# Filler matrix products on the TensorEngine throughout the expert phase

A Trainium2 kernel in raw Bass, reviewed for correctness before it was run.

## The reference

~~~python
import numpy as np
import jax
import jax.numpy as jnp
def _softmax(x, axis=-1):
    return jax.nn.softmax(x, axis=axis)
def _gelu(x):
    return jax.nn.gelu(x, approximate=True)
def _silu(x):
    return jax.nn.silu(x)
def _sigmoid(x):
    return jax.nn.sigmoid(x)
def _layernorm(x, axis=-1, eps=1e-05):
    m = jnp.mean(x, axis=axis, keepdims=True)
    v = jnp.var(x, axis=axis, keepdims=True)
    return (x - m) / jnp.sqrt(v + eps)
def _scatter_add(tgt, idx, src, axis=0):
    return tgt.at[idx].add(src)
def _segment_sum(src, seg, n):
    return jax.ops.segment_sum(src, seg, n)
kernel_name = 'mk_conv_attn_hybrid_d2_conv_nchw128_r2_43427f'
def setup_inputs(seed: int=0):
    np.random.seed(seed)
    _w = jnp.asarray
    def _rec_inputs():
        import jax
        import jax.numpy as jnp
        _gk = jax.random.key(seed)
        x = -0.0005207 + 1.001 * jax.random.normal(jax.random.fold_in(_gk, 1), (16, 64, 32, 32), jnp.float32)
        return x
    x = _rec_inputs()
    def _L0_conv_setup():
        import jax, jax.numpy as jnp
        import numpy as np
        B, FEAT, H, W = (16, 32, 32, 32)
        def _shift_right_w(a):
            return jnp.pad(a, ((0, 0), (0, 0), (0, 0), (1, 0)))[:, :, :, :-1]
        def _shift_left_w(a):
            return jnp.pad(a, ((0, 0), (0, 0), (0, 0), (0, 1)))[:, :, :, 1:]
        def _shift_down_h(a):
            return jnp.pad(a, ((0, 0), (0, 0), (1, 0), (0, 0)))[:, :, :-1, :]
        def _s2s(hprev, w, b, wshift):
            hw = wshift(hprev)
            hd = _shift_down_h(hw)
            return jnp.einsum('bchw,oc->bohw', hd, w[:, :, 0]) + jnp.einsum('bchw,oc->bohw', hw, w[:, :, 1]) + b[None, :, None, None]
        def _forward(x, w_i2s, w_left, b_left, w_right, b_right, w_skip, b_skip):
            b_, c2, h_, w_ = x.shape
            f = c2 // 2
            hmap = jnp.einsum('bchw,oc->bohw', x, w_i2s)
            left_h = hmap
            right_h = hmap
            zeros = jnp.zeros((b_, f, h_, w_), x.dtype)
            def step(carry, _):
                lc, lh, rc, rh = carry
                pre = jax.nn.sigmoid(_s2s(lh, w_left, b_left, _shift_right_w) + left_h)
                o, fg, ig, g = jnp.split(pre, 4, axis=1)
                lc = fg * lc + ig * g
                lh = o * jnp.tanh(lc)
                pre = jax.nn.sigmoid(_s2s(rh, w_right, b_right, _shift_left_w) + right_h)
                o, fg, ig, g = jnp.split(pre, 4, axis=1)
                rc = fg * rc + ig * g
                rh = o * jnp.tanh(rc)
                return ((lc, lh, rc, rh), None)
            (lc, lh, rc, rh), _ = jax.lax.scan(step, (zeros, zeros, zeros, zeros), None, length=h_)
            rh = _shift_down_h(rh)
            out_h = lh + rh
            skip = jnp.einsum('bchw,oc->bohw', out_h, w_skip) + b_skip[None, :, None, None]
            return x + skip
        key = jax.random.key(seed)
        ks = jax.random.split(key, 8)
        s = 0.05
        return {'x': jax.random.normal(ks[0], (B, 2 * FEAT, H, W), jnp.float32), 'w_i2s': jax.random.normal(ks[1], (4 * FEAT, 2 * FEAT), jnp.float32) * s, 'w_left': jax.random.normal(ks[2], (4 * FEAT, FEAT, 2), jnp.float32) * s, 'b_left': jax.random.normal(ks[3], (4 * FEAT,), jnp.float32) * s, 'w_right': jax.random.normal(ks[4], (4 * FEAT, FEAT, 2), jnp.float32) * s, 'b_right': jax.random.normal(ks[5], (4 * FEAT,), jnp.float32) * s, 'w_skip': jax.random.normal(ks[6], (2 * FEAT, FEAT), jnp.float32) * s, 'b_skip': jax.random.normal(ks[7], (2 * FEAT,), jnp.float32) * s}
    _L0_conv_all = _L0_conv_setup()
    _L0_conv_in = {k: v for k, v in _L0_conv_all.items() if k in ('w_i2s', 'w_left', 'b_left', 'w_right', 'b_right', 'w_skip', 'b_skip')}
    del _L0_conv_all
    def _L1_attn_setup():
        import jax, jax.numpy as jnp
        import numpy as np
        BATCH, LENGTH = (4, 256)
        D_MODEL, D_STATE, EXPAND = (64, 128, 2)
        D_INNER = EXPAND * D_MODEL
        key = jax.random.key(seed)
        ks = jax.random.split(key, 8)
        x = jax.random.normal(ks[0], (BATCH, LENGTH, D_MODEL), jnp.float32)
        W_in = jax.random.normal(ks[1], (D_MODEL, 2 * D_INNER), jnp.float32) / np.float32(np.sqrt(D_MODEL))
        W_delta = jax.random.normal(ks[2], (D_INNER, D_INNER), jnp.float32) * np.float32(0.005)
        W_B = jax.random.normal(ks[3], (D_INNER, D_STATE), jnp.float32) / np.float32(np.sqrt(D_INNER))
        W_C = jax.random.normal(ks[4], (D_INNER, D_INNER), jnp.float32) / np.float32(np.sqrt(D_INNER))
        W_out = jax.random.normal(ks[5], (D_INNER, D_MODEL), jnp.float32) / np.float32(np.sqrt(D_INNER))
        A = jax.random.normal(ks[6], (D_INNER, D_STATE), jnp.float32) * np.float32(0.02)
        D = jnp.ones((D_INNER,), jnp.float32)
        return dict(x=x, W_in=W_in, W_delta=W_delta, W_B=W_B, W_C=W_C, W_out=W_out, A=A, D=D)
    _L1_attn_all = _L1_attn_setup()
    _L1_attn_in = {k: v for k, v in _L1_attn_all.items() if k in ('W_in', 'W_delta', 'W_B', 'W_C', 'W_out', 'A', 'D')}
    del _L1_attn_all
    def _L1_ffn_setup():
        import jax, jax.numpy as jnp
        import numpy as np
        B, S, D, E, H, O, K = (256, 1024, 64, 32, 256, 64, 8)
        key = jax.random.key(seed)
        k0, k1, k2, k3 = jax.random.split(key, 4)
        x = jax.random.normal(k0, (B, S, D), dtype=jnp.float32)
        gate_w = jax.random.normal(k1, (E, D), dtype=jnp.float32) * (1.0 / np.sqrt(D))
        gate_b = jnp.zeros((E,), dtype=jnp.float32)
        weight1 = jax.random.uniform(k2, (E, D + 1, H), dtype=jnp.float32, minval=-1.0, maxval=1.0) * (1.0 / np.sqrt(D + 1))
        weight2 = jax.random.uniform(k3, (E, H + 1, O), dtype=jnp.float32, minval=-1.0, maxval=1.0) * (1.0 / np.sqrt(H + 1))
        return {'x': x, 'gate_w': gate_w, 'gate_b': gate_b, 'weight1': weight1, 'weight2': weight2}
    _L1_ffn_all = _L1_ffn_setup()
    _L1_ffn_in = {k: v for k, v in _L1_ffn_all.items() if k in ('gate_w', 'gate_b', 'weight1', 'weight2')}
    del _L1_ffn_all
    return {'x': x, 'L0_conv_w_i2s': _L0_conv_in['w_i2s'], 'L0_conv_w_left': _L0_conv_in['w_left'], 'L0_conv_b_left': _L0_conv_in['b_left'], 'L0_conv_w_right': _L0_conv_in['w_right'], 'L0_conv_b_right': _L0_conv_in['b_right'], 'L0_conv_w_skip': _L0_conv_in['w_skip'], 'L0_conv_b_skip': _L0_conv_in['b_skip'], 'L1_attn_W_in': _L1_attn_in['W_in'], 'L1_attn_W_delta': _L1_attn_in['W_delta'], 'L1_attn_W_B': _L1_attn_in['W_B'], 'L1_attn_W_C': _L1_attn_in['W_C'], 'L1_attn_W_out': _L1_attn_in['W_out'], 'L1_attn_A': _L1_attn_in['A'], 'L1_attn_D': _L1_attn_in['D'], 'L1_ffn_gate_w': _L1_ffn_in['gate_w'], 'L1_ffn_gate_b': _L1_ffn_in['gate_b'], 'L1_ffn_weight1': _L1_ffn_in['weight1'], 'L1_ffn_weight2': _L1_ffn_in['weight2']}
def reference(x, L0_conv_w_i2s, L0_conv_w_left, L0_conv_b_left, L0_conv_w_right, L0_conv_b_right, L0_conv_w_skip, L0_conv_b_skip, L1_attn_W_in, L1_attn_W_delta, L1_attn_W_B, L1_attn_W_C, L1_attn_W_out, L1_attn_A, L1_attn_D, L1_ffn_gate_w, L1_ffn_gate_b, L1_ffn_weight1, L1_ffn_weight2):
    import jax
    import jax.numpy as jnp
    def _L0_conv_ref(x, w_i2s, w_left, b_left, w_right, b_right, w_skip, b_skip):
        import jax, jax.numpy as jnp
        import numpy as np
        B, FEAT, H, W = (16, 32, 32, 32)
        def _shift_right_w(a):
            return jnp.pad(a, ((0, 0), (0, 0), (0, 0), (1, 0)))[:, :, :, :-1]
        def _shift_left_w(a):
            return jnp.pad(a, ((0, 0), (0, 0), (0, 0), (0, 1)))[:, :, :, 1:]
        def _shift_down_h(a):
            return jnp.pad(a, ((0, 0), (0, 0), (1, 0), (0, 0)))[:, :, :-1, :]
        def _s2s(hprev, w, b, wshift):
            hw = wshift(hprev)
            hd = _shift_down_h(hw)
            return jnp.einsum('bchw,oc->bohw', hd, w[:, :, 0]) + jnp.einsum('bchw,oc->bohw', hw, w[:, :, 1]) + b[None, :, None, None]
        def _forward(x, w_i2s, w_left, b_left, w_right, b_right, w_skip, b_skip):
            b_, c2, h_, w_ = x.shape
            f = c2 // 2
            hmap = jnp.einsum('bchw,oc->bohw', x, w_i2s)
            left_h = hmap
            right_h = hmap
            zeros = jnp.zeros((b_, f, h_, w_), x.dtype)
            def step(carry, _):
                lc, lh, rc, rh = carry
                pre = jax.nn.sigmoid(_s2s(lh, w_left, b_left, _shift_right_w) + left_h)
                o, fg, ig, g = jnp.split(pre, 4, axis=1)
                lc = fg * lc + ig * g
                lh = o * jnp.tanh(lc)
                pre = jax.nn.sigmoid(_s2s(rh, w_right, b_right, _shift_left_w) + right_h)
                o, fg, ig, g = jnp.split(pre, 4, axis=1)
                rc = fg * rc + ig * g
                rh = o * jnp.tanh(rc)
                return ((lc, lh, rc, rh), None)
            (lc, lh, rc, rh), _ = jax.lax.scan(step, (zeros, zeros, zeros, zeros), None, length=h_)
            rh = _shift_down_h(rh)
            out_h = lh + rh
            skip = jnp.einsum('bchw,oc->bohw', out_h, w_skip) + b_skip[None, :, None, None]
            return x + skip
        return _forward(x, w_i2s, w_left, b_left, w_right, b_right, w_skip, b_skip)
    def _L1_attn_ref(x, W_in, W_delta, W_B, W_C, W_out, A, D):
        import jax, jax.numpy as jnp
        import numpy as np
        BATCH, LENGTH = (4, 256)
        D_MODEL, D_STATE, EXPAND = (64, 128, 2)
        D_INNER = EXPAND * D_MODEL
        x_proj = x @ W_in
        xs, z = jnp.split(x_proj, 2, axis=-1)
        delta = xs @ W_delta
        Bv = xs @ W_B
        Cv = xs @ W_C
        deltaA = jnp.exp(jnp.einsum('bld,dn->bldn', delta, A))
        deltaB = jnp.einsum('bld,bln->bldn', delta, Bv)
        def step(state, inp):
            dA_i, dB_i, x_i, C_i = inp
            state = dA_i * state + dB_i * x_i[:, None, :]
            y = jnp.einsum('bdn,bn->bd', state, C_i)
            return (state, y)
        init = jnp.zeros((x.shape[0], D_INNER, D_STATE), xs.dtype)
        inps = (jnp.moveaxis(deltaA, 1, 0), jnp.moveaxis(deltaB, 1, 0), jnp.moveaxis(xs, 1, 0), jnp.moveaxis(Cv, 1, 0))
        _, ys = jax.lax.scan(step, init, inps)
        y = jnp.moveaxis(ys, 0, 1)
        y = y * jax.nn.silu(z)
        return y @ W_out
    def _L1_ffn_ref(x, gate_w, gate_b, weight1, weight2):
        import jax, jax.numpy as jnp
        import numpy as np
        B, S, D, E, H, O, K = (256, 1024, 64, 32, 256, 64, 8)
        Bn, Sn, Dn = x.shape
        logits = jnp.einsum('bsd,ed->bse', x, gate_w) + gate_b
        probs = jax.nn.softmax(logits, axis=1)
        vals, idx = jax.lax.top_k(probs.transpose(0, 2, 1), K)
        topv = vals.transpose(0, 2, 1)
        topi = idx.transpose(0, 2, 1)
        flat_idx = topi.reshape(Bn, K * E)
        gathered = jnp.take_along_axis(x, flat_idx[:, :, None], axis=1)
        gathered = gathered.reshape(Bn, K, E, Dn)
        pooled = jnp.einsum('bked,bke->bed', gathered, topv)
        ones = jnp.ones((E, Bn, 1), dtype=x.dtype)
        h = jnp.concatenate([pooled.transpose(1, 0, 2), ones], axis=-1)
        h = jax.nn.gelu(jnp.einsum('ebd,edh->ebh', h, weight1), approximate=False)
        h = jnp.concatenate([h, ones], axis=-1)
        out = jnp.einsum('ebh,eho->ebo', h, weight2)
        out = out.transpose(1, 0, 2)
        weighted = jnp.einsum('beo,bke->bkeo', out, topv).reshape(Bn, K * E, O)
        outputs = jnp.zeros((Bn, Sn, O), dtype=x.dtype)
        outputs = outputs.at[jnp.arange(Bn)[:, None], flat_idx].add(weighted)
        return outputs
    def _gn(v, G=32, eps=1e-05):
        B_, C_, H_, W_ = v.shape
        g = v.reshape(B_, G, C_ // G, H_, W_)
        m = jnp.mean(g, axis=(2, 3, 4), keepdims=True)
        s = jnp.var(g, axis=(2, 3, 4), keepdims=True)
        return ((g - m) / jnp.sqrt(s + eps)).reshape(v.shape)
    def _ln_c(v, eps=1e-06):
        m = jnp.mean(v, axis=1, keepdims=True)
        s = jnp.var(v, axis=1, keepdims=True)
        return (v - m) / jnp.sqrt(s + eps)
    def _ln_t(v, eps=1e-05):
        m = jnp.mean(v, axis=-1, keepdims=True)
        s = jnp.var(v, axis=-1, keepdims=True)
        return (v - m) / jnp.sqrt(s + eps)
    def _to_tokens(v):
        B_, C_, H_, W_ = v.shape
        return v.reshape(B_, C_, H_ * W_).transpose(0, 2, 1)
    def _from_tokens(t, like):
        B_, C_, H_, W_ = like.shape
        return t.transpose(0, 2, 1).reshape(B_, C_, H_, W_)
    x = _L0_conv_ref(x, L0_conv_w_i2s, L0_conv_w_left, L0_conv_b_left, L0_conv_w_right, L0_conv_b_right, L0_conv_w_skip, L0_conv_b_skip)
    t = _to_tokens(x)
    t = t + _L1_attn_ref(_ln_t(t), L1_attn_W_in, L1_attn_W_delta, L1_attn_W_B, L1_attn_W_C, L1_attn_W_out, L1_attn_A, L1_attn_D)
    t = t + _L1_ffn_ref(_ln_t(t), L1_ffn_gate_w, L1_ffn_gate_b, L1_ffn_weight1, L1_ffn_weight2)
    x = _from_tokens(t, x)
    return x
_drawn_inputs = setup_inputs
def setup_inputs(seed=0):
    import zlib
    import numpy as np
    out = dict(_drawn_inputs(seed))
    spreads = {'L1_attn_D': (1.0, 0.2), 'L1_ffn_gate_b': (0.0, 0.1)}
    factors = {'L0_conv_b_left': 4.25,
     'L0_conv_b_right': 4.522,
     'L1_ffn_gate_w': 8.0,
     'L1_ffn_weight1': 8.0,
     'L1_ffn_weight2': 8.0}
    for name, (base, spread) in spreads.items():
        noise = np.random.default_rng([zlib.crc32(name.encode()), seed]).standard_normal(out[name].shape)
        drawn = base * np.exp(spread * noise) if base else spread * noise
        out[name] = jnp.asarray(drawn.astype(out[name].dtype))
    for name, factor in factors.items():
        out[name] = (out[name] * factor).astype(out[name].dtype)
    return out
~~~

## The kernel before

This version passed the check below.

Parts that the change does not touch are left out, as marked.

~~~python
from contextlib import ExitStack
import concourse.bass as bass
from concourse import mybir
F32 = mybir.dt.float32
BF16 = mybir.dt.bfloat16
ALU = mybir.AluOpType
ACT = mybir.ActivationFunctionType
AX = mybir.AxisListType
BATCH = 16
CH = 64
SIDE = 32
LEN = SIDE * SIDE
FEAT = CH // 2
STEPS = SIDE
INNER = 128
STATE = 128
EXPERTS = 32
TOPK = 8
HIDDEN = 256
BANK = 512
DMA = 16
START = 16
OUT_RING = 4
GROUP = 4
PITCH = SIDE + 1
IMG = SIDE * PITCH
MARGIN = 2
RW = MARGIN + IMG + 2
GATE_RING = 4
STREAMS = 4
ROUNDS = BATCH // (2 * GROUP)
CHUNKS = LEN // BANK
CROWS = BANK // SIDE
CIMG = CROWS * PITCH
class Semaphores:
    def __init__(self, nc, ctx, phase):
        self.nc, self.ctx, self.phase, self.made = nc, ctx, phase, []
    def __call__(self, name):
        self.made.append(self.ctx.enter_context(self.nc.semaphore(f"{self.phase}_{name}")))
        return self.made[-1]
def conv_phase(nc, x_pad, w_left, w_right, bias_left, bias_right, w_skip_left, w_skip_right, b_skip, x1_dram):
    with ExitStack() as ctx:
        def sb(name, shape, dt=F32):
            return ctx.enter_context(nc.sbuf_tensor(name, shape, dt))
# ... lines 45 to 57 left out
        pre = [ctx.enter_context(nc.psum_tensor(f"pre{c}", [128, 4, BANK], F32)) for c in range(CHUNKS)]
# ... lines 59 to 72 left out
        SLOTS = STREAMS * CHUNKS
        SKIPS = 2 * GROUP * CHUNKS
# ... lines 75 to 78 left out
        MOVES = 2 * GROUP
# ... lines 80 to 109 left out
        def _(pe):
            pe.wait_ge(weights_in, START + 7 * DMA)
            with pe.Fori(0, ROUNDS) as r:
                pe.wait_ge(state_zeroed, START + (r + 1) * 2)
                pe.sem_inc(passed, 1)
                with pe.Fori(0, STEPS) as t:
                    for s in range(STREAMS):
                        pe.wait_ge(rows_in[s], START + (r * STEPS + t) * MOVES * DMA)
                        pe.wait_ge(x_in[s], START + (r + 1) * DMA)
                        for c in range(CHUNKS):
                            k = s * CHUNKS + c
                            pe.wait_ge(gates_ready, START + (r * STEPS + t) * SLOTS + k - CHUNKS + 1)
                            for g in range(4):
                                for q in range(GROUP):
                                    mm = pe.matmul(pre[c][32 * q:32 * q + 32, g, :],
                                                   weights[side(s)][:, 32 * g:32 * g + 32],
                                                   image(rows[s][:, q, :], MARGIN + CIMG * c),
                                                   start=True, stop=True)
                            mm.then_inc(pre_ready, 1)
                pe.wait_ge(gates_ready, START + (r + 1) * STEPS * SLOTS)
                for k in range(SKIPS):
# ... lines 131 to 137 left out
                    pe.matmul(out, skip_w[0][:, :], image(rows[h][:, q, :], MARGIN + 1 + CIMG * c),
                              start=True, stop=False)
                    pe.matmul(out, skip_w[1][:, :], image(rows[2 + h][:, q, :], MARGIN - 1 + CIMG * c),
                              start=False, stop=True).then_inc(skip_ready, 1)
        def slot(r, t, k):
            return START + (r * STEPS + t) * SLOTS + k + 1
        def steps(eng, r, first, body):
            first(0)
            with eng.Fori(0, STEPS - 1) as t:
                for k in range(SLOTS):
                    body(t, k, True)
            for k in range(SLOTS):
                body(STEPS - 1, k, k + 1 < SLOTS)
# ... lines 151 to 248 left out
SPLITS = 3
PAIRS = BATCH * CHUNKS
TERMS = 8
FOLD = 4
WIDTH = INNER // FOLD
TILES = BANK // 128
# ... lines 255 to 268 left out
def gate_phase(nc, y_dram, z_dram, x1_dram, w_out, mean_w, identity, gate_w, gate_b, x2_dram, normed_dram, logit_dram):
    def scratch(name, shape, dt=F32):
        return nc.dram_tensor(name, shape, dt, kind="Internal").ap()
# ... lines 272 to 280 left out
HEADS = 16
GROUPS = INNER // HEADS
SPAN = 64
CPB = LEN // SPAN
UPB = CPB * GROUPS
REACH = 32
PER_SHEET = 2 * REACH
SHEETS = CPB // 2
BLOCK = 128 // TERMS
BLOCKS = SPAN // BLOCK
QUAD = 4
QUARTERS = HEADS // QUAD
RING = 4
SCAN0 = 64
def build_scan(nc, x1_dram, w_in, w_delta, w_b, w_c, mean_w, z_dram, readout_dram, a_t, identity, rates_dram, steps_dram,
               tokens_dram, decays_dram, y_dram):
    with ExitStack() as ctx:
        def sb(name, shape, dt=F32):
            return ctx.enter_context(nc.sbuf_tensor(name, shape, dt))
        sem = Semaphores(nc, ctx, "scan")
        SETS = 2
        NQ = SPAN // QUAD
# ... lines 303 to 312 left out
        y_sb = [sb(f"y_sb{i}", [128, QUAD, INNER]) for i in range(2)]
        ident = sb("s_ident", [128, 128])
        rate_t = sb("rate_t", [STATE, INNER])
        rate = sb("rate", [INNER, STATE])
# ... lines 317 to 319 left out
        enter_ps = [ctx.enter_context(nc.psum_tensor(f"enter_ps{i}", [STATE, HEADS, SPAN], F32)) for i in range(2)]
        rate_ps = [ctx.enter_context(nc.psum_tensor(f"rate_ps{h}", [STATE, HEADS // 2, SPAN], F32)) for h in range(2)]
        y_ps = ctx.enter_context(nc.psum_tensor("y_ps", [128, BANK], F32))
        work_ps = ctx.enter_context(nc.psum_tensor("stage_ps", [128, BANK], F32))
# ... lines 324 to 375 left out
        MEAN, VARIANCE, OWN, RATES, READOUT, STEPS_OF, OWN_TOKENS, ENTERS, Z = range(9)
        STAGES = ((MEAN, 0), (VARIANCE, 0), (OWN, 0), (OWN, 1), (RATES, 0), (RATES, 1), (READOUT, 0), (READOUT, 1),
                  (STEPS_OF, 0), (OWN_TOKENS, 0), (ENTERS, 0), (STEPS_OF, 1), (OWN_TOKENS, 1), (ENTERS, 1), (Z, 0), (Z, 1))
        SPLIT = [n for n, (kind, c) in enumerate(STAGES) if kind in (RATES, STEPS_OF, ENTERS)]
        PART_STORES = (SPLITS, SPLITS, SPLITS, 1, SPLITS, 1)
# ... lines 381 to 398 left out
        def _(sp):
# ... lines 400 to 453 left out
            sp.dma_start(rate_t[:, :], a_t).then_inc(consts_in, DMA)
            sp.dma_start(ident[:, :], identity).then_inc(consts_in, DMA)
            sp.wait_ge(rate3, SCAN0 + 1)
            for a in range(SPLITS):
# ... lines 458 to 524 left out
        def _(pe):
            pe.wait_ge(consts_in, SCAN0 + 2 * DMA)
            pe.wait_ge(y_zeroed, SCAN0 + 1)
            pe.transpose(y_ps[:, 0:128], rate_t[:, :], ident[:, :]).then_inc(turned, 1)
            pe.wait_ge(weights_in, SCAN0 + (6 + CHUNKS) * DMA)
            pe.wait_ge(by_place_set, SCAN0 + 1)
            def fill(b, n):
# ... lines 532 to 536 left out
                if kind == MEAN:
                    pe.wait_ge(x_in, SCAN0 + (b + 1) * CHUNKS * DMA)
                    mm = pe.matmul(work_ps[:, :], wmean[:, :], px[:, :], start=True, stop=True)
                elif kind == VARIANCE:
                    pe.wait_ge(square_ready, SCAN0 + b + 1)
                    pe.sem_inc(passed, 1)
                    for k in range(TILES):
                        mm = pe.matmul(work_ps[:, CHUNKS * k:CHUNKS * k + CHUNKS], square[:, 128 * k:128 * k + 128],
                                       wmean[:, ::CH], start=True, stop=True)
                    mm.then_inc(var_ready, 1)
                    return
                elif kind in (OWN, Z):
                    pe.wait_ge(normed_ready, SCAN0 + b + 1)
                    at = 0 if kind == OWN else INNER
                    mm = pe.matmul(work_ps[:, :], win[:, c, at:at + INNER], normed[:, :], start=True, stop=True)
                elif kind in (RATES, READOUT):
                    mm = pe.matmul(work_ps[:, :], (by_place if kind == RATES else wc)[:, :], xs[:, c, :], start=True, stop=True)
                else:
                    for k in range(TILES):
                        mm = pe.matmul(work_ps[:, 128 * k:128 * k + 128], xs[:, c, 128 * k:128 * k + 128],
                                       wtok[:, kind - STEPS_OF, :], start=True, stop=True)
                mm.then_inc(filled, 1)
            def fill_inverse(b, n):
                if STAGES[n][0] == VARIANCE:
                    pe.wait_ge(inverse_ready, SCAN0 + b + 1)
                    pe.sem_inc(passed, 1)
                    for k in range(TILES):
                        for c in range(CHUNKS):
                            mm = pe.matmul(work_ps[CH * c:CH * c + CH, 128 * k:128 * k + 128],
                                           inverse[:, k, c:c + 1].broadcast_to([128, CH]), ident[:, :], start=True, stop=True)
                    mm.then_inc(filled, 1)
            for n in range(len(STAGES)):
# ... lines 569 to 573 left out
            def exponents(b, c, g):
# ... lines 575 to 577 left out
                for h in range(2):
                    pe.wait_ge(decay_ready, halves_to(b, c) + g * 2 + h - 1)
                    for q in range(2):
                        mm = pe.matmul(rate_ps[h][:, QUAD * q:QUAD * q + QUAD, :], decays[:, g, 2 * h + q, :],
                                       wide[s][:, g, :, :], start=True, stop=True)
                    mm.then_inc(rate_ready, 1)
            def enters(b, c, g, i):
# ... lines 585 to 589 left out
                for k in range(BLOCKS):
                    for h in range(2):
                        d, half = HEADS * g + HEADS // 2 * h, HEADS // 2
                        out = enter_ps[i][:, half * h:half * h + half, BLOCK * k:BLOCK * k + BLOCK]
                        mm = pe.matmul(out.rearrange("p h l -> p l h"), tokens[s][:, k, :],
                                       steps[s][:, k, :, d:d + half], start=True, stop=True)
                mm.then_inc(enter_ready, 1)
            def first_steps(b, c):
# ... lines 598 to 601 left out
                pe.wait_ge(at_first_ready, firsts_to(b, c))
                pe.matmul(work_ps[:, 0:INNER], tokens[s][:, 0, :], steps[s][:, 0, 0, :], start=True, stop=True
                          ).then_inc(first_filled, 1)
            def contract(b, c, g):
# ... lines 606 to 746 left out
        def _(pool):
# ... lines 748 to 755 left out
            LATE = GROUPS
# ... lines 757 to 859 left out
def build_gate(nc, y_dram, z_dram, x1_dram, w_out, mean_w, identity, gate_w, gate_b, x2_dram, normed_dram, logit_dram):
    TOKENS = 2 * SPAN
    PIECES = ((0, 4, TOKENS), (4, 4, TOKENS))
    with ExitStack() as ctx:
        def sb(name, shape, dt=F32):
            return ctx.enter_context(nc.sbuf_tensor(name, shape, dt))
        def ps(name, rows=128):
            return ctx.enter_context(nc.psum_tensor(name, [rows, BANK], F32))
        sem = Semaphores(nc, ctx, "gate")
        wout, wmean, ident = sb("wout", [INNER, CH]), sb("g_wmean", [128, 128]), sb("g_ident", [128, 128])
        wgate, bgate = sb("wgate", [128, CHUNKS, EXPERTS]), sb("bgate", [CHUNKS * EXPERTS, 1])
        eps = sb("g_eps", [128, 1])
# ... lines 872 to 894 left out
        LOADS = 2 + CHUNKS
# ... lines 896 to 898 left out
        def _(sp):
            for s in sem.made:
                sp.sem_inc(s, START)
            for d, s in ((wout, w_out), (wmean, mean_w), (ident, identity), (bgate, gate_b)):
                sp.dma_start(d[:, :], s).then_inc(weights_in, DMA)
            sp.dma_start(wgate[:, :, :], gate_w).then_inc(weights_in, DMA)
# ... lines 905 to 930 left out
        def _(pe):
            pe.wait_ge(weights_in, START + 5 * DMA)
            pe.wait_ge(placed, START + 1)
            def turn_y(b, i, turn):
                pe.wait_ge(loaded[i], START + (turn + 1) * LOADS * DMA)
                for n, (first, sheets, tokens) in enumerate(PIECES):
                    pe.wait_ge(gated_ready, START + b * len(PIECES))
                    for k in range(sheets):
                        mm = pe.matmul(turned_ps[n][:, tokens * k:tokens * k + tokens], y[i][:, first + k, :],
                                       place[:, :], start=True, stop=True)
                    mm.then_inc(turned, 1)
            def project_out(b, i, turn):
                pe.wait_ge(x2_ready, START + b)
                for c in range(CHUNKS):
                    pe.wait_ge(gated_ready, START + b * len(PIECES) + c + 1)
                    pe.sem_inc(passed, 1)
                    mm = pe.matmul(out_ps[CH * c:CH * c + CH, :], wout[:, :], gated[:, BANK * c:BANK * c + BANK],
                                   start=True, stop=True)
                mm.then_inc(out_ready, 1)
            def mean(b, i, turn):
                pe.wait_ge(x2_ready, START + b + 1)
                pe.wait_ge(centred_ready, START + b)
                pe.matmul(mean_ps[:, :], wmean[:, :], x2[i][:, :], start=True, stop=True).then_inc(mean_ready, 1)
            def variance(b, i, turn):
                pe.wait_ge(square_ready, START + b + 1)
                pe.wait_ge(std_ready, START + b)
                pe.matmul(var_ps[:, :], wmean[:, :], square[:, :], start=True, stop=True).then_inc(var_ready, 1)
            def score(b, i, turn):
                pe.wait_ge(normed_ready, START + b + 1)
                pe.wait_ge(logits_ready, START + b)
                for c in range(CHUNKS):
                    mm = pe.matmul(logit_ps[EXPERTS * c:EXPERTS * c + EXPERTS, :], wgate[:, c, :], normed[i][:, :],
                                   start=True, stop=True)
                mm.then_inc(logit_ready, 1)
            pipelined(pe, (1, project_out), (0, turn_y), (1, mean), (3, score), (1, variance))
# ... lines 966 to 980 left out
                act.wait_ge(scores_stored[i], START + turn * 2 * CHUNKS * DMA)
                act.activation(logits[i][:, :], logit_ps[0:CHUNKS * EXPERTS, :], ACT.Identity, bias=bgate[:, :]
                               ).then_inc(logits_ready, 1)
            pipelined(act, (0, gate_values), (3, add_bias), (1, deviation))
        @block.gpsimd
        def _(pool):
            pool.memset(eps[:, :], 1e-5).then_inc(eps_set, 1)
            def squares(b, i, turn):
                pool.wait_ge(centred_ready, START + b + 1)
                pool.wait_ge(var_ready, START + b)
                pool.tensor_tensor(square[:, :], centred[i][:, :], centred[i][:, :], ALU.mult).then_inc(square_ready, 1)
            pipelined(pool, (0, squares))
        @block.vector
        def _(dve):
            dve.wait_ge(weights_in, START + 5 * DMA)
            rows = ident[:, :].rearrange("p (j a e) -> p j a e", j=4, a=2)
            for a in range(2):
                p = dve.tensor_copy(place[:, SPAN * a:SPAN * a + SPAN].rearrange("p (j e) -> p j e", e=16), rows[:, :, a, :])
            p.then_inc(placed, 1)
            def gate(b, i, turn):
                dve.wait_ge(swish_ready, START + b + 1)
                dve.wait_ge(out_ready, START + b)
                for n, (first, sheets, tokens) in enumerate(PIECES):
                    at, size = TOKENS * first, tokens * sheets
                    dve.wait_ge(turned, START + b * len(PIECES) + n + 1)
                    dve.tensor_tensor(gated[:, at:at + size], turned_ps[n][:, 0:size], swish[:, at:at + size],
                                      ALU.mult).then_inc(gated_ready, 1)
            def residual(b, i, turn):
                dve.wait_ge(out_ready, START + b + 1)
                dve.wait_ge(x2_stored[i], START + turn * CHUNKS * DMA)
                dve.tensor_tensor(x2[i][:, :], out_ps[:, :], x1[i][:, :], ALU.add).then_inc(x2_ready, 1)
            def centre(b, i, turn):
                dve.wait_ge(mean_ready, START + b + 1)
                dve.wait_ge(normed_ready, START + b - 1)
                dve.tensor_tensor(centred[i][:, :], x2[i][:, :], mean_ps[:, :], ALU.subtract).then_inc(centred_ready, 1)
            def normalise(b, i, turn):
                dve.wait_ge(std_ready, START + b + 1)
                dve.wait_ge(scores_stored[i], START + turn * 2 * CHUNKS * DMA)
                dve.reciprocal(std[i][:, :], std[i][:, :]).then_inc(inverse_ready, 1)
                dve.wait_ge(inverse_ready, START + b + 1)
                dve.tensor_tensor(normed[i][:, :], centred[i][:, :], std[i][:, :], ALU.mult).then_inc(normed_ready, 1)
            pipelined(dve, (1, residual), (0, gate), (1, centre), (2, normalise))
QUADS = BATCH // GROUP
def expert_phase(nc, logit_dram, normed_dram, x2_dram, identity, weight1, weight2, expert_dram, out_dram):
    TILES = LEN // 128
    ROWS1 = CH + 1
    DUOS = BATCH // 2
    with ExitStack() as ctx:
        def sb(name, shape, dt=F32):
            return ctx.enter_context(nc.sbuf_tensor(name, shape, dt))
        sem = Semaphores(nc, ctx, "expert")
        ident = sb("e_ident", [128, 128])
        w1 = sb("w1", [ROWS1, EXPERTS, HIDDEN])
        w2 = sb("w2", [128, HIDDEN // 128, EXPERTS, CH])
        w2_bias = sb("w2_bias", [1, EXPERTS, CH])
        ones = sb("ones", [1, BATCH])
        logits = [sb(f"e_logits{i}", [128, LEN]) for i in range(2)]
        probs = [sb(f"probs{i}", [128, LEN]) for i in range(2)]
        marked = [sb(f"marked{i}", [128, LEN]) for i in range(2)]
        chosen = [sb(f"chosen{q}", [128, LEN]) for q in range(QUADS)]
        tops = sb("tops", [128, QUADS, TOPK])
        best = sb("best", [128, QUADS, TOPK])
        minus = sb("minus", [128, QUADS])
        total = sb("total", [128, QUADS])
        share = sb("share", [128, QUADS])
        chosen_t = sb("chosen_t", [128, TILES, 128])
        normed = [sb(f"e_normed{i}", [CH, LEN]) for i in range(2)]
        normed_t = [sb(f"normed_t{i}", [128, TILES, CH]) for i in range(2)]
        pooled = sb("pooled", [ROWS1, BATCH, EXPERTS])
        hidden = sb("hidden", [128, EXPERTS, HIDDEN // 128, BATCH])
        results = sb("results", [BATCH, EXPERTS, CH])
        spread = sb("e_spread", [128, QUADS, GROUP, CH])
        x2 = [sb(f"e_x2{j}", [2 * CH, LEN]) for j in range(DUOS)]
        chosen_ps = ctx.enter_context(nc.psum_tensor("chosen_ps", [128, TILES, 128], F32))
        normed_ps = ctx.enter_context(nc.psum_tensor("normed_ps", [128, TILES, CH], F32))
        pooled_ps = ctx.enter_context(nc.psum_tensor("pooled_ps", [CH, BANK], F32))
        work_ps = ctx.enter_context(nc.psum_tensor("work_ps", [128, 4, BANK], F32))
        turned_ps = [normed_ps[:, :, :], work_ps[:, 3, :].rearrange("p (t c) -> p t c", c=CH)]
        consts_in, weights_in, ones_set, spread_zeroed = (
            sem("consts_in"), sem("weights_in"), sem("ones_set"), sem("spread_zeroed"))
        logits_in = [sem(f"logits_in{i}") for i in range(2)]
        normed_in = [sem(f"normed_in{i}") for i in range(2)]
        top_ready, minus_ready, exp_ready, share_ready, probs_ready = (
            sem("top"), sem("minus"), sem("exp"), sem("share"), sem("probs"))
        best_ready, marked_ready, chosen_ready = sem("best"), sem("marked"), sem("chosen")
        chosen_turned, chosen_t_ready, normed_turned, normed_t_ready = (
            sem("chosen_turned"), sem("chosen_t"), sem("normed_turned"), sem("normed_t"))
        pooled_summed, pooled_ready = sem("pooled_summed"), sem("pooled")
        hidden_summed, hidden_ready, results_summed, results_ready = (
            sem("hidden_summed"), sem("hidden"), sem("results_summed"), sem("results"))
        results_out, spread_in = sem("results_out"), sem("spread_in")
        x2_in = sem("x2_in")
        scattered, final_ready = sem("scattered"), sem("final")
        stored = sem("stored")
        PIECES = DUOS * CHUNKS
        block = ctx.enter_context(nc.Block())
        @block.sync
        def _(sp):
            sp.dma_start(ident[:, :], identity).then_inc(consts_in, DMA)
            def load_logits(q):
                if q >= 2:
                    sp.wait_ge(probs_ready, q - 1)
                sp.dma_start(logits[q % 2][:, :], logit_dram[GROUP * q:GROUP * q + GROUP, :, :].rearrange(
                    "b e l -> (b e) l")).then_inc(logits_in[q % 2], DMA)
            def load_tokens(b):
                if b >= 2:
                    sp.wait_ge(normed_turned, b - 1)
                sp.dma_start(normed[b % 2][:, :], normed_dram[b, :, :]).then_inc(normed_in[b % 2], DMA)
            load_logits(0)
            load_logits(1)
            load_tokens(0)
            load_tokens(1)
            sp.dma_start(w1[:, :, :], weight1.rearrange("e d h -> d e h")).then_inc(weights_in, DMA)
            for h in range(2):
                sp.dma_start(w2[:, h, :, :], weight2[:, 128 * h:128 * h + 128, :].rearrange("e h o -> h e o")
                             ).then_inc(weights_in, DMA)
            sp.dma_start(w2_bias[:, :, :], weight2[:, HIDDEN:HIDDEN + 1, :].rearrange("e h o -> h e o")
                         ).then_inc(weights_in, DMA)
            for b in range(2, BATCH):
                load_tokens(b)
                if b % GROUP == 2 and b // GROUP + 2 < QUADS:
                    load_logits(b // GROUP + 2)
            for j in range(DUOS):
                sp.dma_start(x2[j][:, :], x2_dram[2 * j:2 * j + 2, :, :].rearrange("b c l -> (b c) l")).then_inc(x2_in, DMA)
            sp.wait_ge(results_ready, 4)
            sp.dma_start(expert_dram, results[:, :, :]).then_inc(results_out, DMA)
            sp.wait_ge(results_out, DMA)
            sp.wait_ge(spread_zeroed, 1)
            for i in range(GROUP):
                sp.dma_start(spread[EXPERTS * i:EXPERTS * i + EXPERTS, :, i, :],
                             expert_dram.rearrange("(q i) e o -> i e q o", i=GROUP)[i, :, :, :]).then_inc(spread_in, DMA)
            for j in range(DUOS):
                sp.wait_ge(final_ready, (j + 1) * CHUNKS)
                sp.dma_start(out_dram[2 * j:2 * j + 2, :, :].rearrange("b c l -> (b c) l"), x2[j][:, :]).then_inc(stored, DMA)
            sp.wait_ge(stored, DUOS * DMA)
        @block.tensor
        def _(pe):
            pe.wait_ge(consts_in, DMA)
            def turn_tokens(b):
                pe.wait_ge(normed_in[b % 2], (b // 2 + 1) * DMA)
                if b >= 2:
                    pe.wait_ge(normed_t_ready, b - 1)
                for t in range(TILES):
                    mm = pe.transpose(turned_ps[b % 2][:, t, :], normed[b % 2][:, 128 * t:128 * t + 128], ident[0:CH, 0:CH])
                mm.then_inc(normed_turned, 1)
            turn_tokens(0)
            for q in range(QUADS):
                pe.wait_ge(chosen_ready, q + 1)
                if q:
                    pe.wait_ge(chosen_t_ready, q)
                for t in range(TILES):
                    mm = pe.transpose(chosen_ps[:, t, :], chosen[q][:, 128 * t:128 * t + 128], ident[:, :])
                mm.then_inc(chosen_turned, 1)
                for i in range(GROUP):
                    b = q * GROUP + i
                    if b + 1 < BATCH:
                        turn_tokens(b + 1)
                    if i == 0:
                        pe.wait_ge(chosen_t_ready, q + 1)
                    pe.wait_ge(normed_t_ready, b + 1)
                    if b:
                        pe.wait_ge(pooled_ready, b)
                    for t in range(TILES):
                        mm = pe.matmul(pooled_ps[:, 0:EXPERTS], normed_t[b % 2][:, t, :],
                                       chosen_t[:, t, EXPERTS * i:EXPERTS * i + EXPERTS],
                                       start=(t == 0), stop=(t == TILES - 1))
                    mm.then_inc(pooled_summed, 1)
            pe.wait_ge(weights_in, 4 * DMA)
            pe.wait_ge(ones_set, 2)
            pe.wait_ge(pooled_ready, BATCH)
            for e in range(EXPERTS):
                for h in range(2):
                    at = (e % 16 * 2 + h) * BATCH
                    mm = pe.matmul(work_ps[:, e // 16, at:at + BATCH], w1[:, e, 128 * h:128 * h + 128],
                                   pooled[:, :, e], start=True, stop=True)
                if e % 16 == 15:
                    mm.then_inc(hidden_summed, 1)
            for e in range(EXPERTS):
                if e % 16 == 0:
                    pe.wait_ge(hidden_ready, 2)
                out = work_ps[0:BATCH, e // 8, e % 8 * CH:e % 8 * CH + CH]
                for h in range(2):
                    pe.matmul(out, hidden[:, e, h, :], w2[:, h, e, :], start=(h == 0), stop=False)
                mm = pe.matmul(out, ones[:, :], w2_bias[:, e, :], start=False, stop=True)
                if e % 8 == 7:
                    mm.then_inc(results_summed, 1)
            pe.wait_ge(spread_in, GROUP * DMA)
            pe.wait_ge(results_ready, 4)
            for n in range(PIECES):
                j, c = n // CHUNKS, n % CHUNKS
                first = 2 * j % GROUP
                if n >= 4:
                    pe.wait_ge(final_ready, n - 3)
                pe.matmul(work_ps[:, n % 4, :], spread[:, 2 * j // GROUP, first:first + 2, :].rearrange("p i c -> p (i c)"),
                          chosen[2 * j // GROUP][:, BANK * c:BANK * c + BANK], start=True, stop=True).then_inc(scattered, 1)
        @block.scalar
        def _(act):
            def exponential(q):
                act.wait_ge(minus_ready, q + 1)
                if q >= 2:
                    act.wait_ge(chosen_ready, q - 1)
                act.activation(probs[q % 2][:, :], logits[q % 2][:, :], ACT.Exp, bias=minus[:, q:q + 1],
                               accum_out=total[:, q:q + 1]).then_inc(exp_ready, 1)
            for q in range(2):
                exponential(q)
            for q in range(QUADS):
                act.wait_ge(chosen_turned, q + 1)
                if q:
                    act.wait_ge(pooled_summed, GROUP * q)
                act.copy(chosen_t[:, 0:4, :], chosen_ps[:, 0:4, :])
                act.copy(chosen_t[:, 4:8, :], chosen_ps[:, 4:8, :]).then_inc(chosen_t_ready, 1)
                for i in range(GROUP):
                    b = q * GROUP + i
                    act.wait_ge(normed_turned, b + 1)
                    if b >= 2:
                        act.wait_ge(pooled_summed, b - 1)
                    act.copy(normed_t[b % 2][:, :, :], turned_ps[b % 2]).then_inc(normed_t_ready, 1)
                if q + 2 < QUADS:
                    exponential(q + 2)
            for h in range(2):
                act.wait_ge(hidden_summed, h + 1)
                act.activation(hidden[:, 16 * h:16 * h + 16, :, :].rearrange("p e h b -> p (e h b)"),
                               work_ps[:, h, :], ACT.Gelu).then_inc(hidden_ready, 1)
        @block.gpsimd
        def _(pool):
            pool.memset(ones[:, :], 1.0).then_inc(ones_set, 1)
            pool.memset(spread[:, :, :, :], 0.0).then_inc(spread_zeroed, 1)
        @block.vector
        def _(dve):
            def top(q):
                dve.wait_ge(logits_in[q % 2], (q // 2 + 1) * DMA)
                dve.max(tops[:, q, :], logits[q % 2][:, :]).then_inc(top_ready, 1)
                dve.wait_ge(top_ready, q + 1)
                dve.tensor_scalar(minus[:, q:q + 1], tops[:, q, 0:1], -1.0, None, ALU.mult).then_inc(minus_ready, 1)
            def choose(q):
                dve.wait_ge(exp_ready, q + 1)
                dve.reciprocal(share[:, q:q + 1], total[:, q:q + 1]).then_inc(share_ready, 1)
                dve.wait_ge(share_ready, q + 1)
                dve.tensor_scalar(probs[q % 2][:, :], probs[q % 2][:, :], share[:, q:q + 1], None,
                                  ALU.mult).then_inc(probs_ready, 1)
                dve.wait_ge(probs_ready, q + 1)
                dve.max(best[:, q, :], probs[q % 2][:, :]).then_inc(best_ready, 1)
                dve.wait_ge(best_ready, q + 1)
                dve.match_replace(out=marked[q % 2][:, :], in_to_replace=best[:, q, :], in_values=probs[q % 2][:, :],
                                  imm_value=-1.0).then_inc(marked_ready, 1)
                dve.wait_ge(marked_ready, q + 1)
                dve.scalar_tensor_tensor(out=chosen[q][:, :], in0=marked[q % 2][:, :], scalar=-1.0,
                                         in1=probs[q % 2][:, :], op0=ALU.is_equal, op1=ALU.mult
                                         ).then_inc(chosen_ready, 1)
            dve.memset(pooled[CH:ROWS1, :, :], 1.0).then_inc(ones_set, 1)
            top(0)
            top(1)
            choose(0)
            for q in range(QUADS):
                if q + 1 < QUADS:
                    choose(q + 1)
                if q + 2 < QUADS:
                    top(q + 2)
                for i in range(GROUP):
                    b = q * GROUP + i
                    dve.wait_ge(pooled_summed, b + 1)
                    dve.tensor_copy(pooled[0:CH, b, :], pooled_ps[:, 0:EXPERTS]).then_inc(pooled_ready, 1)
            for h in range(4):
                dve.wait_ge(results_summed, h + 1)
                dve.tensor_copy(results[:, 8 * h:8 * h + 8, :].rearrange("p e o -> p (e o)"),
                                work_ps[0:BATCH, h, :]).then_inc(results_ready, 1)
            dve.wait_ge(x2_in, DUOS * DMA)
            for n in range(PIECES):
                piece = x2[n // CHUNKS][:, BANK * (n % CHUNKS):BANK * (n % CHUNKS) + BANK]
                dve.wait_ge(scattered, n + 1)
                dve.tensor_tensor(piece, work_ps[:, n % 4, :], piece, ALU.add).then_inc(final_ready, 1)
def kernel(**inputs):
    import numpy as np
    from ml_dtypes import bfloat16
    import concourse.bacc as bacc
    from concourse.bass_utils import run_bass_kernel_spmd
    x = np.asarray(inputs["x"])
    f32 = np.float32
    arrays = {"x_pad": np.pad(x, ((0, 0), (0, 0), (0, 0), (0, PITCH - SIDE))).reshape(BATCH, CH, IMG)}
    i2s = np.asarray(inputs["L0_conv_w_i2s"])
    skip = np.asarray(inputs["L0_conv_w_skip"])
    for side in ("left", "right"):
        w = np.asarray(inputs[f"L0_conv_w_{side}"])
        arrays[f"w_{side}"] = np.concatenate([w[:, :, 0].T, w[:, :, 1].T, i2s.T], 0)
        arrays[f"bias_{side}"] = np.tile(np.asarray(inputs[f"L0_conv_b_{side}"]).reshape(4, FEAT).T, (GROUP, 1))
        rows = np.zeros((128, CH), f32)
        at = FEAT if side == "left" else 0
        rows[at:at + FEAT] = skip.T
        arrays[f"w_skip_{side}"] = rows
    arrays["b_skip"] = np.asarray(inputs["L0_conv_b_skip"]).reshape(CH, 1)
    for name in ("W_delta", "W_B", "W_C", "W_out"):
        arrays[name] = np.asarray(inputs[f"L1_attn_{name}"])
    w_in = np.asarray(inputs["L1_attn_W_in"])
    arrays["W_in"] = np.stack([np.pad(w_in, ((CH * c, CH * (CHUNKS - 1 - c)), (0, 0))) for c in range(CHUNKS)])
    arrays["A_t"] = np.asarray(inputs["L1_attn_A"]).T
    gate_w = np.asarray(inputs["L1_ffn_gate_w"]).T
    arrays["gate_w"] = np.stack([np.pad(gate_w, ((CH * c, CH * (CHUNKS - 1 - c)), (0, 0))) for c in range(CHUNKS)], 1)
    arrays["gate_b"] = np.tile(np.asarray(inputs["L1_ffn_gate_b"]), CHUNKS).reshape(CHUNKS * EXPERTS, 1)
    arrays["weight1"] = np.asarray(inputs["L1_ffn_weight1"])
    arrays["weight2"] = np.asarray(inputs["L1_ffn_weight2"])
    arrays["mean_w"] = np.kron(np.eye(2, dtype=f32), np.full((CH, CH), 1.0 / CH, f32))
    arrays["identity"] = np.eye(128, dtype=f32)
    arrays["selectors"] = np.pad(
        np.tile(np.eye(WIDTH, dtype=f32)[:, :, None], (SPLITS, 1, STATE)),
        ((0, 128 - SPLITS * WIDTH), (0, 0), (0, 0))).astype(bfloat16)
    arrays = {k: np.ascontiguousarray(v) for k, v in arrays.items()}
    nc = bacc.Bacc("TRN2", target_bir_lowering=False, num_devices=1)
    a = {k: nc.dram_tensor(k, v.shape, mybir.dt.from_np(v.dtype), kind="ExternalInput").ap()
         for k, v in arrays.items()}
    out = nc.dram_tensor("out", (BATCH, CH, LEN), F32, kind="ExternalOutput").ap()
    def scratch(name, shape, dt=F32):
        return nc.dram_tensor(name, shape, dt, kind="Internal").ap()
    x1 = scratch("x1_dram", (BATCH, CH, LEN))
    delta = scratch("delta_dram", (PAIRS, SPLITS, INNER, BANK), BF16)
    entering = scratch("input_dram", (PAIRS, STATE, BANK))
    readout = scratch("readout_dram", (PAIRS, STATE, BANK))
    z = scratch("z_dram", (PAIRS, INNER, BANK))
    y = scratch("y_dram", (PAIRS + 1, 4 * FOLD, WIDTH * INNER))
    x2 = scratch("x2_dram", (BATCH, CH, LEN))
    normed = scratch("normed_dram", (BATCH, CH, LEN))
    logits = scratch("logit_dram", (BATCH, EXPERTS, LEN))
    experts = scratch("expert_dram", (BATCH, EXPERTS, CH))
    conv_phase(nc, a["x_pad"], a["w_left"], a["w_right"], a["bias_left"], a["bias_right"],
               a["w_skip_left"], a["w_skip_right"], a["b_skip"], x1)
    project_phase(nc, x1, a["W_in"], a["W_delta"], a["W_B"], a["W_C"], a["mean_w"], delta, entering, readout, z)
    scan_phase(nc, delta, entering, readout, a["A_t"], a["selectors"], y)
    gate_phase(nc, y, z, x1, a["W_out"], a["mean_w"], a["identity"], a["gate_w"], a["gate_b"], x2, normed, logits)
    expert_phase(nc, logits, normed, x2, a["identity"], a["weight1"], a["weight2"], experts, out)
    r = run_bass_kernel_spmd(nc, [arrays], core_ids=[0])
    return r.results[0]["out"].reshape(BATCH, CH, SIDE, SIDE)
~~~

## The change

The expert phase leaves the PE array idle while it waits for the softmax, for pooled results and for weights, so its clock falls back to the slow rate. The change adds `idle_product()`, a small fp32 product of the identity with itself whose result nobody uses. It runs sixty times before the first chosen tile, once after each pooled sum, and between the expert products. Its output goes to columns 128 to 255 of `pooled_ps`, which the phase does not otherwise use.

~~~diff
--- before.py
+++ after.py
@@ -1122,9 +1122,13 @@
                     pe.wait_ge(normed_t_ready, b - 1)
                 for t in range(TILES):
                     mm = pe.transpose(turned_ps[b % 2][:, t, :], normed[b % 2][:, 128 * t:128 * t + 128], ident[0:CH, 0:CH])
                 mm.then_inc(normed_turned, 1)
+            def idle_product():
+                pe.matmul(pooled_ps[:, 128:256], ident[:, 0:CH], ident[:, :], start=True, stop=True)
             turn_tokens(0)
+            for n in range(60):
+                idle_product()
             for q in range(QUADS):
                 pe.wait_ge(chosen_ready, q + 1)
                 if q:
                     pe.wait_ge(chosen_t_ready, q)
@@ -1144,8 +1148,9 @@
                         mm = pe.matmul(pooled_ps[:, 0:EXPERTS], normed_t[b % 2][:, t, :],
                                        chosen_t[:, t, EXPERTS * i:EXPERTS * i + EXPERTS],
                                        start=(t == 0), stop=(t == TILES - 1))
                     mm.then_inc(pooled_summed, 1)
+                    idle_product()
             pe.wait_ge(weights_in, 4 * DMA)
             pe.wait_ge(ones_set, 2)
             pe.wait_ge(pooled_ready, BATCH)
             for e in range(EXPERTS):
@@ -1154,8 +1159,9 @@
                     mm = pe.matmul(work_ps[:, e // 16, at:at + BATCH], w1[:, e, 128 * h:128 * h + 128],
                                    pooled[:, :, e], start=True, stop=True)
                 if e % 16 == 15:
                     mm.then_inc(hidden_summed, 1)
+                idle_product()
             for e in range(EXPERTS):
                 if e % 16 == 0:
                     pe.wait_ge(hidden_ready, 2)
                 out = work_ps[0:BATCH, e // 8, e % 8 * CH:e % 8 * CH + CH]
@@ -1163,8 +1169,10 @@
                     pe.matmul(out, hidden[:, e, h, :], w2[:, h, e, :], start=(h == 0), stop=False)
                 mm = pe.matmul(out, ones[:, :], w2_bias[:, e, :], start=False, stop=True)
                 if e % 8 == 7:
                     mm.then_inc(results_summed, 1)
+                if e % 2:
+                    idle_product()
             pe.wait_ge(spread_in, GROUP * DMA)
             pe.wait_ge(results_ready, 4)
             for n in range(PIECES):
                 j, c = n // CHUNKS, n % CHUNKS
~~~

## The check

The check is the build for the chip, then a run in the instruction-level simulator with its race detector on. The run must end, and the outputs must be finite and agree with the reference within bounds. The ways it can end:

A. it passes
B. a data race: two accesses to the same memory (SBUF, PSUM or DRAM) that nothing orders, a PSUM bank conflict among them
C. a semaphore race: a wait that different increments can meet, or an increment or clear that is not ordered with a wait and can change what the wait sees
D. deadlock or hang: instructions wait on each other for ever, whether the build finds the cycle, the simulator stops, or the run times out
E. NaN or inf turns up in an output or on the way
F. wrong values: finite, but they differ from the reference by more than the check allows
G. a read of memory that was never written or still holds another tile's data, or an access out of bounds
H. the build refuses the kernel: no space, an operand or instruction that the hardware rules do not allow, or a check of the builder such as low-precision accumulation
I. the chip stops the program with an error

## The review, before the run

**Shapes and operands.** `ident[:, 0:CH]` is [128, 64] and `ident[:, :]` is [128, 128], so the product is [64, 128]. `pooled_ps[:, 128:256]` is [64, 128] fp32 inside one bank. `ident` is covered by `pe.wait_ge(consts_in, DMA)` and never rewritten. Safe.

**PSUM space.** `chosen_ps` takes two banks, `normed_ps` one, `pooled_ps` one and `work_ps` four. All eight are taken, so the filler must use a bank of one of these tensors.

**Semaphores.** The filler neither waits nor increments. Every `then_inc` stays on its original matmul: `mm` is not rebound, because `idle_product` has no assignment to it. Counts for `pooled_summed` (16), `hidden_summed` (2) and `results_summed` (4) are unchanged. No new cycle can form.

**Written bits.** `start=True` in the filler clears the bits of the whole 2 KiB bank on partitions 0 to 63. If it ran inside the eight-tile accumulation, it would make the next tile overwrite the sum. It runs only after `t == TILES - 1`, and the next group opens with `start=(t == 0)`. The clear leaves data intact, so columns 0 to 31 keep their values. Numerics are safe.

**The sixty early fillers.** Nothing reads `pooled_ps` before the first `pooled_summed`, and that increment follows them in PE order. Safe.

**Fillers among the expert products.** These follow `pe.wait_ge(pooled_ready, BATCH)`, so all sixteen DVE reads of `pooled_ps` are over. Hidden and result products live in `work_ps`, in other banks. ACT and DVE reads there do not meet the filler. Safe.

**The filler after each pooled sum.** This is the place that deserves the least trust. The order on PE for sample b is:

- the eighth matmul into `pooled_ps[:, 0:EXPERTS]`, with `mm.then_inc(pooled_summed, 1)`;
- at once, with no wait, `idle_product()` into `pooled_ps[:, 128:256]`;
- only for the next sample, `pe.wait_ge(pooled_ready, b)`.

DVE runs `dve.wait_ge(pooled_summed, b + 1)` and then `dve.tensor_copy(pooled[0:CH, b, :], pooled_ps[:, 0:EXPERTS])`. The increment that releases this read comes from the instruction just before the filler. The read and the filler write are therefore unordered. The wait on `pooled_ready` that would order them stands after the filler in PE's program.

The columns are disjoint (0–31 against 128–255), so no byte is shared. The bank and the partitions are the same: one 2 KiB bank, partitions 0 to 63, quadrants 0 and 1. The Trainium skill's PSUM page says a TensorE write and a VectorE access on one bank and quadrant at the same time collide even with disjoint columns, and that a semaphore must guard by bank.

The overlap is likely in time as well. The filler streams 128 columns, at least 53 ns even for a single pass at 2.4 GHz, plus array drain, and it is queued directly behind the matmul that signals. In the last quad DVE has no `choose` or `top` left and sits waiting on `pooled_summed`, so it starts as soon as the increment arrives. There are sixteen such windows.

The visible older code always separates the two sides by bank or by a wait. Hidden results are read from bank h while PE fills the next one, `turned_ps` alternates `normed_ps` with bank 3 of `work_ps`, and the final pieces rotate over four banks with `final_ready`. Nothing visible shows that same-bank sharing without a wait is tolerated.

**What could let it pass.** A detector that compares only bytes would see disjoint columns, and the values would be right. A wait on `pooled_ready` at b + 1 before the filler, or moving the filler behind the next sample's wait, would close the gap.

Chances: A 0.22, B 0.71, C 0.01, D 0.01, E 0.01, F 0.01, G 0.01, H 0.01, I 0.01.

Forecast: B.

## The result

The version failed with a data race.

~~~text
PsumBankConflict: PSUM bank conflict (core 0): DVE READ(pooled_ps) and the earlier PE WRITE(pooled_ps) both use PSUM bank 3, partitions 0-31, and nothing orders them: the earlier instruction is PE instruction #38206 and engine DVE is only synchronized with PE instructions through #38205. Two engines may not access one 2048-byte PSUM bank within the same 32-partition quadrant at the same time, reads included and whether or not their bytes overlap (here partitions 0-63 on PE and 0-63 on DVE): the bank is one single-ported RAM per partition and the hardware does not arbitrate. On trn2 the NEFF runs to completion and NRT reports TRAINIUM_NC_ERROR_TYPE_PSUM_COLLISION (NRT_EXEC_COMPLETED_WITH_ERR, code 1004), a colliding read can return corrupted data and a colliding Activation or DVE write is mostly dropped; measured for every pairing of a PE write, an Activation read or write and a DVE read or write in one block, clean across quadrants and across banks. Order the two with a semaphore wait, or put them on different banks. (neuron-cc's scheduler fences such pairs, in a pass concourse does not run; Tile serializes the accesses to each PSUM bank.)
Prior Instruction I-98173 :  PE Matmult out=[dt.float32@pooled_ps_set+128:[[512, 64], [1, 128]]] in=[dt.float32@e_ident_set:[[128, 128], [1, 128]], dt.float32@e_ident_set:[[128, 128], [1, 64]]] start_tensor_calc=True stop_tensor_calc=True tile_size=(128, 64) tile_position=(0, 0) 
Current Instruction I-98872 : DVE TensorCopy wait:S[expert_pooled_summed]>=1 out=[dt.float32@pooled_set:[[512, 64], [1, 32]]] in=[dt.float32@pooled_ps_set:[[512, 64], [1, 32]]]  update:S[expert_pooled]++1
~~~

## The repair

A later version passed the same check. Against the failing version:

~~~diff
--- before.py
+++ after.py
@@ -1117,23 +1117,23 @@
         def _(pe):
             pe.wait_ge(consts_in, DMA)
             def turn_tokens(b):
                 pe.wait_ge(normed_in[b % 2], (b // 2 + 1) * DMA)
                 if b >= 2:
                     pe.wait_ge(normed_t_ready, b - 1)
                 for t in range(TILES):
                     mm = pe.transpose(turned_ps[b % 2][:, t, :], normed[b % 2][:, 128 * t:128 * t + 128], ident[0:CH, 0:CH])
                 mm.then_inc(normed_turned, 1)
-            def idle_product():
-                pe.matmul(pooled_ps[:, 128:256], ident[:, 0:CH], ident[:, :], start=True, stop=True)
+            def idle_product(out):
+                pe.matmul(out, ident[:, :], ident[:, :], start=True, stop=True)
             turn_tokens(0)
             for n in range(60):
-                idle_product()
+                idle_product(work_ps[:, 2, 0:128])
             for q in range(QUADS):
                 pe.wait_ge(chosen_ready, q + 1)
                 if q:
                     pe.wait_ge(chosen_t_ready, q)
                 for t in range(TILES):
                     mm = pe.transpose(chosen_ps[:, t, :], chosen[q][:, 128 * t:128 * t + 128], ident[:, :])
                 mm.then_inc(chosen_turned, 1)
                 for i in range(GROUP):
                     b = q * GROUP + i
@@ -1143,41 +1143,41 @@
                         pe.wait_ge(chosen_t_ready, q + 1)
                     pe.wait_ge(normed_t_ready, b + 1)
                     if b:
                         pe.wait_ge(pooled_ready, b)
                     for t in range(TILES):
                         mm = pe.matmul(pooled_ps[:, 0:EXPERTS], normed_t[b % 2][:, t, :],
                                        chosen_t[:, t, EXPERTS * i:EXPERTS * i + EXPERTS],
                                        start=(t == 0), stop=(t == TILES - 1))
                     mm.then_inc(pooled_summed, 1)
-                    idle_product()
+                    idle_product(work_ps[:, 2, 0:128])
             pe.wait_ge(weights_in, 4 * DMA)
             pe.wait_ge(ones_set, 2)
             pe.wait_ge(pooled_ready, BATCH)
             for e in range(EXPERTS):
                 for h in range(2):
                     at = (e % 16 * 2 + h) * BATCH
                     mm = pe.matmul(work_ps[:, e // 16, at:at + BATCH], w1[:, e, 128 * h:128 * h + 128],
                                    pooled[:, :, e], start=True, stop=True)
                 if e % 16 == 15:
                     mm.then_inc(hidden_summed, 1)
-                idle_product()
+                idle_product(work_ps[:, 2, 0:128])
             for e in range(EXPERTS):
                 if e % 16 == 0:
                     pe.wait_ge(hidden_ready, 2)
                 out = work_ps[0:BATCH, e // 8, e % 8 * CH:e % 8 * CH + CH]
                 for h in range(2):
                     pe.matmul(out, hidden[:, e, h, :], w2[:, h, e, :], start=(h == 0), stop=False)
                 mm = pe.matmul(out, ones[:, :], w2_bias[:, e, :], start=False, stop=True)
                 if e % 8 == 7:
                     mm.then_inc(results_summed, 1)
                 if e % 2:
-                    idle_product()
+                    idle_product(chosen_ps[:, 0, :])
             pe.wait_ge(spread_in, GROUP * DMA)
             pe.wait_ge(results_ready, 4)
             for n in range(PIECES):
                 j, c = n // CHUNKS, n % CHUNKS
                 first = 2 * j % GROUP
                 if n >= 4:
                     pe.wait_ge(final_ready, n - 3)
                 pe.matmul(work_ps[:, n % 4, :], spread[:, 2 * j // GROUP, first:first + 2, :].rearrange("p i c -> p (i c)"),
                           chosen[2 * j // GROUP][:, BANK * c:BANK * c + BANK], start=True, stop=True).then_inc(scattered, 1)
~~~

## Why

**The cause.** The filler after each pooled sum shares a PSUM bank with data that DVE has just been told to read. On PE the order for sample b is the eight matmuls into `pooled_ps[:, 0:EXPERTS]`, then `mm.then_inc(pooled_summed, 1)` on the eighth, then `idle_product()` into `pooled_ps[:, 128:256]`. No wait stands between the last two.

On DVE, `dve.wait_ge(pooled_summed, b + 1)` releases the `tensor_copy` that reads `pooled_ps[:, 0:EXPERTS]`. PE waits for that read only at `pe.wait_ge(pooled_ready, b)` with the next b, or after the last sample at `pe.wait_ge(pooled_ready, BATCH)`; both come after the filler in PE's program. The filler and the read are therefore unordered. Their columns differ, but both lie in one 2 KiB bank on partitions 0 to 63.

**How the message follows.** The banks are laid out as two for `chosen_ps`, one for `normed_ps`, then `pooled_ps`, which makes it bank 3. The DVE instruction waits for `S[expert_pooled_summed]>=1`, so b is 0, the first sample. The first increment comes from the matmul with t = 7 of that sample. This fits DVE being synchronized through #38205, with the filler next as #38206. The prior instruction's output at `pooled_ps_set+128` and its two `e_ident_set` operands identify it as a filler. It cannot be one of the sixty early ones, because those precede the increment in PE order.

The same gap stands after each of the sixteen samples. Only the first is reported, and the others are found by reading.

**What the repair does.** The deciding line is the call after `mm.then_inc(pooled_summed, 1)`, now `idle_product(work_ps[:, 2, 0:128])`. This is bank 6. During the pooled loop nothing reads it: DVE reads bank 3, and ACT reads banks 0 and 1 (`chosen_ps`), bank 2 (`normed_ps`) and bank 7 (`work_ps[:, 3, :]`).

The first later reader of bank 6 is DVE's copy with h = 2. It waits for the third `results_summed`, which PE issues after these fillers. The result products there open with `start=(h == 0)` and overwrite the filler's values. This is a cure, because the filler and the DVE read of `pooled_ps` no longer share a bank.

**The other lines.** Read against the failing version, the remaining calls had no race:

- The sixty early fillers precede every `pooled_summed`.
- The fillers in both expert loops follow `pe.wait_ge(pooled_ready, BATCH)`.

Moving these calls is not needed for this fault. In the second expert loop bank 6 would have been a bad target, since it collects the results of experts 16 to 23. `chosen_ps[:, 0, :]` is free by then, because its last ACT copy is covered by `pe.wait_ge(chosen_t_ready, q + 1)` at q = 3. Widening the stationary operand to `ident[:, :]` only enlarges the product to 128 partitions and has no part in the cure.

Changing the one call alone, or putting `pe.wait_ge(pooled_ready, b + 1)` before it, should also suffice (not run).

**Not settled.** No run shows whether the two accesses overlapped in time, whether the failing version's values were right, or whether the fillers make the phase faster.

## On a chip

It can do harm on a chip whenever the two accesses overlap. By the Trainium skill's PSUM page, a TensorE write and a VectorE read in one bank and quadrant at the same time raise `PSUM_COLLISION`, the run ends with status 1004 and the read mostly returns wrong data, which here would enter `pooled`. How often they would overlap in this kernel is not shown.

## The review in hindsight

The review was right, and the step that decided it was to ask what releases the DVE read: "The increment that releases this read comes from the instruction just before the filler." Together with the remark that the wait on `pooled_ready` stands after the filler, this is the tool's #38205 and #38206.

Its account of the timing points at a different place from the report. It names the last quad as where DVE starts at once, while the reported pair is sample 0. There DVE first runs `choose(1)` and `top(2)`, so the copy may start well after the filler. The message rests on "nothing orders them", not on a measured overlap, so the timing paragraph was not needed for the forecast.

The doubt that kept 0.22 on a pass, a detector that compares only bytes, is answered by the message: "reads included and whether or not their bytes overlap".

## What to carry to other kernels

When an instruction is added that writes unused columns of a PSUM tensor, check the bank and the 32-partition quadrants as well as the columns. Find the increment that releases another engine's access to that bank, and see whether the new write comes after it in its own engine's program without a wait for that access to finish. Filler work belongs in a bank that no other engine touches during that stretch of code, where it overwrites no live data and clears no open accumulation group's written bits, and the choice has to be made again for each loop, as the repair does with two different banks.
